# A change to a kernel

A Trainium2 kernel in raw Bass. Each change is traced through the code before it is run; then its result is given, and at the end why.

## The kernel

This version passes the check below. Parts that the changes do not touch are left out, as marked.

~~~python
import concourse.bass as bass
from concourse import mybir
P = 128
B, S, D = 16, 128, 256
H, HD = 16, 16
N = B * S
PAIRS = B // 2
E = 12
HR, HS = 3 * D, 2 * D
KC = D // P
TAU = 1.5
EPS = 1e-5
FILL = -1e30
TILES = N // P
SLOTS = (2 * N + (P - 1) * E + (E - 2)) // P
RING = 3
# ... lines 17 to 19 left out
VW = 2 * HD
ROWS = E + 2
BW = 2 * HR + D
SHARED_ROW, V_ROW = E, E + 1
C_ID, C_UP = 0, P
# ... lines 25 to 31 left out
def build(nc, x_d, ctx_d, pad_d, sub_d, wq_d, wk_d, wv_d, bq_d, bk_d, bias_d, ws1_d, ws2_d, w1_d,
# ... lines 33 to 36 left out
    vec, act, pool, pe_ = nc.vector, nc.scalar, nc.gpsimd, nc.tensor
    xn2_dram = nc.dram_tensor("xn2_dram", (N, D), f32, kind="Internal").ap()
    rows_in = nc.dram_tensor("rows_in", (SLOTS * P, D), f32, kind="Internal").ap()
# ... lines 40 to 47 left out
    def put(name, shape, dt, where=at):
        t = nc.alloc_sbuf_tensor_at(name, shape, dt, offset=where[0])
        offset_of[name] = where[0]
        where[0] += (size(shape, dt) + 31) // 32 * 32
        return t
# ... lines 53 to 55 left out
    bias_tab = put("bias_tab", [2 * ROWS, BW], f32r)
# ... lines 57 to 59 left out
    sel_v = put("sel_v", [2 * ROWS, P], f32r)
# ... lines 61 to 63 left out
    wr = put("wr", [P, KC, E], f32)
    br = put("br", [P, E], f32)
    logits = put("logits", [P, TILES, E], f32)
    xrow = put("xrow", [P, D], f32)
# ... lines 68 to 81 left out
    tab_ring = put("tab_ring", [P, SLOTS], i32)
# ... lines 83 to 100 left out
    xn2p = put("xn2p", [P, 2, D], f32, own)
    cbuf = put("cbuf", [P, 2, D], f32, own)
# ... lines 103 to 110 left out
    aTh = [put(f"aTh{i}", [P, KC, 256], f32r, low) for i in range(2)]
    aTl = [put(f"aTl{i}", [P, KC, 256], f32r, low) for i in range(2)]
# ... lines 113 to 115 left out
    v_sb = [put(f"v_sb{i}", [P, 2, H, VW], f32, low) for i in range(2)]
    prob = [put(f"prob{i}", [P, 2, 4, P], f32, low) for i in range(2)]
    probT = put("probT", [P, 2, 4, P], f32, low)
    assert low[0] <= ring_at + 2 * SLOT_W * 4, low[0] - ring_at - 2 * SLOT_W * 4
    wk1 = [work_at[0]]
    xn1 = put("xn1", [P, 2, D], f32, wk1)
    att = put("att", [P, D], f32, wk1)
    rden = put("rden", [P, H], f32, wk1)
    nmax = put("nmax", [P, 2, 4], f32, wk1)
    bqs = put("bqs", [P, 4], f32, wk1)
    bqc = put("bqc", [P, 4], f32, wk1)
# ... lines 127 to 133 stand in the diff
    pro = [offset_of["stage1"]]
    wq_raw = put("wq_raw", [P, KC, 512], f32, pro)
    wk_raw = put("wk_raw", [P, KC, 512], f32, pro)
    wv_raw = put("wv_raw", [P, KC, D], f32, pro)
# ... lines 138 to 161 left out
    slot_r = put("slot_r", [P, SLOTS], f32, rt)
    assert rt[0] <= nc.sbuf_top
    ga = [ring_at]
    gath = put("gath", [P, TILES, 2, D], f32, ga)
    ident = const[:, C_ID:C_ID + P]
    ps_s = nc.alloc_psum_tensor("ps_s", [P, 4, 512], f32)
# ... lines 168 to 173 stand in the diff
        "const_in", "x_in", "x_rest_in", "ctx_in", "wq_in", "wk_in", "wv_in"))
    bias_in, mask_in, misc_in, zero_out, shared_in = map(sem, (
# ... lines 176 to 178 left out
    scores_ready, shifted, maxed, exp_done, pt_ready, pt_copied, pv_done, normed = map(sem, (
        "scores_ready", "shifted", "maxed", "exp_done", "pt_ready", "pt_copied", "pv_done", "normed"))
    ot_copied, ot_ready = sem("ot_copied"), sem("ot_ready")
    xb_ready, xb_hi, xb_free, ln1_var, ln1_rs, ln2_var, ln2_rs, xn1_ready, xn2_ready, xn2_saved = map(sem, (
# ... lines 183 to 189 left out
    xrow_in, xt_ready, xt_hi, xt_lo = map(sem, ("xrow_in", "xt_ready", "xt_hi", "xt_lo"))
# ... lines 191 to 196 left out
    y_ready, y_done, y_out, sel_up_ready, sel_down_ready = map(sem, (
        "y_ready", "y_done", "y_out", "sel_up_ready", "sel_down_ready"))
# ... lines 199 to 205 stand in the diff
        return [s for s in PLAN[n] if (s not in "rl" or not first) and (s in "rl" or not last)]
    def before(p, n, k, first, last):
        base = len(PROJ) if first else 9 * p + 5
        return base + sum(len(steps(m, first, last)) for m in range(n)) + k
    def index_of(s, p, first, last):
        n = [s in unit for unit in PLAN].index(True)
# ... lines 212 to 220 left out
    UNITS = 4 * PAIRS
    PAIR_STEPS_END = 9 * (PAIRS - 1) + 5 + 2
    block = nc.Block()
    with block:
        @block.sync
        def _(sp):
            sp.dma_start(const[:, :], const_d).then_inc(const_in, 16)
            sp.dma_start(x_all[:, 0:4 * D].rearrange("p (t d) -> p t d", d=D),
                         x_d[0:4 * P, :].rearrange("(t p) d -> p t d", p=P)).then_inc(x_in, 16)
            sp.dma_start(cbuf[:, :, :], ctx_d[0:2 * P, :].rearrange("(t p) d -> p t d", p=P)).then_inc(ctx_in, 16)
            sp.dma_start(wq_raw[:, :, :], wq_d.rearrange("(c p) n -> p c n", p=P)).then_inc(wq_in, 16)
# ... lines 232 to 243 left out
            sp.wait_ge(xb_ready, PROJ.index("cT") + 1)
            load_ctx(1)
            def save_xn2(q):
                sp.wait_ge(xn2_ready, q + 1)
                sp.dma_start(xn2_all[:, bass.ds(q * 2 * D, 2 * D)], xn2p[:, :, :].rearrange("p t d -> p (t d)")).then_inc(xn2_saved, 16)
                sp.dma_start(xn2_dram[bass.ds(q * 2 * P, 2 * P), :].rearrange("(t p) d -> p t d", p=P),
                             xn2p[:, :, :]).then_inc(xn2_saved, 16)
            def pair(p, par, first, last):
                if not last:
                    sp.wait_ge(xb_ready, index_of("cT", p, first, last) + 1)
# ... lines 254 to 257 left out
            with sp.Fori(0, (PAIRS - 4) // 2) as i:
                pair(i * 2 + 1, 1, False, False)
                pair(i * 2 + 2, 0, False, False)
            pair(PAIRS - 3, 1, False, False)
# ... lines 262 to 287 stand in the diff
            sp.wait_ge(stored, 16 * TILES)
        @block.tensor
        def _(pe):
            def transposes(dst, src, n):
                for c in range(KC):
                    for b in range(n):
# ... lines 294 to 307 stand in the diff
                        cols = slice((2 * int(s[1]) + gg) * P, (2 * int(s[1]) + gg + 1) * P)
# ... lines 309 to 315 stand in the diff
                    for b in range(2):
# ... lines 317 to 337 stand in the diff
                b, u = n // 2, n % 2
                U = p * 4 + n
                if not (isinstance(p, int) and p == 0 and n < 2):
                    pe.wait_ge(shifted, U - 1)
                for jj in range(2):
                    j = 2 * u + jj
                    pe_.matmul(ps_s[:, j, :].rearrange("p (g t) -> p g t", g=4), ident_b[:, :],
                               mask_b[:, bass.ds(p * 2 + b, 1), :].broadcast_to([P, 4, P]), start=True, stop=False)
                for jj in range(2):
                    j = 2 * u + jj
                    for g in range(4):
                        for k in (k_hi, k_lo):
                            last = pe_.matmul(ps_s[:, j, g * P:(g + 1) * P],
                                              q_st[par][32 * j:32 * j + 32, g, b * P:(b + 1) * P],
# ... lines 352 to 376 stand in the diff
                for g in range(4):
                    last = pe_.transpose(ps_o[:, g * P:(g + 1) * P], outT[:, g * P:(g + 1) * P], ident)
                last.then_inc(ot_ready, 1)
            pe.wait_ge(consts_ready, 1)
# ... lines 381 to 387 stand in the diff
                for n in range(4):
# ... lines 389 to 412 stand in the diff
                full = 2 * (HR if routed else HS)
                if u == 0:
# ... lines 415 to 417 left out
                if not (isinstance(t, int) and t == 0):
# ... lines 419 to 433 left out
            def hid_transposes(t, u, routed):
                nch = (HR if routed else HS) // 2 // P
                pe.wait_ge(hid_done[u], t + 1)
                if not (isinstance(t, int) and t == 0):
                    pe.wait_ge(ht_lo[u], t)
                for c in range(nch):
                    last = pe_.transpose(ps_t[:, u, c * P:(c + 1) * P], hid[u][:, c * P:(c + 1) * P], ident)
                last.then_inc(ht_ready[u], 1)
            def x_transposes(t):
                pe.wait_ge(xrow_in, (t + 1) * 16)
                if not (isinstance(t, int) and t == 0):
                    pe.wait_ge(xt_lo, t)
                for c in range(KC):
                    last = pe_.transpose(ps_x[:, c * P:(c + 1) * P], xrow[:, c * P:(c + 1) * P], ident)
                last.then_inc(xt_ready, 1)
            def down(t, s, routed, place):
                nch = (HR if routed else HS) // 2 // P
                w1 = W1R if routed else W1S
                w2 = W2R if routed else W2S
                pe.wait_ge(ht_lo[0], t + 1)
                pe.wait_ge(ht_lo[1], t + 1)
                if routed:
                    pe.wait_ge(sel_down_ready, s + 1)
                if not (isinstance(t, int) and t == 0):
                    pe.wait_ge(y_done, t)
                n = 0
                for u in range(2):
                    for c in range(nch):
                        for h, off in ((hTh, 2 * w1), (hTh, 2 * w1 + w2), (hTl, 2 * w1)):
                            a = off + (u * nch + c) * D
                            pe_.matmul(ps_o[:, 0:D], h[u][:, c, :], weights(place, a, D), start=n == 0, stop=False)
                            n += 1
                sel = sel_down if routed else sel_s
                lo_col = 2 * HR if routed else 2 * HS
                pe_.matmul(ps_o[:, 0:D], sel[:, :], bias_tab[:, lo_col:lo_col + D], start=False, stop=True)\
                    .then_inc(y_ready, 1)
# ... lines 470 to 476 left out
            for j in range(TILES):
                last = pe_.matmul(ps_o[:, TILES * E:(TILES + 1) * E], ones_b[:, :], chosen[:, j, :],
                                  start=j == 0, stop=j == TILES - 1)
            last.then_inc(ranks_ready, 1)
            pe.wait_ge(rows_ready, 1)
            pe.wait_ge(xb_free, PAIR_STEPS_END + 2)
# ... lines 483 to 521 stand in the diff
        def _(sc):
            sc.dma_start(bias_raw[:, :], bias_d).then_inc(bias_in, 16)
            sc.dma_start(pad_b[:, :], pad_d.partition_broadcast(P)).then_inc(mask_in, 16)
            sc.dma_start(sub_b[:, :], sub_d).then_inc(mask_in, 16)
            sc.dma_start(bqs[:, :], bq_d).then_inc(misc_in, 16)
            sc.dma_start(bks[:, :], bk_d).then_inc(misc_in, 16)
            sc.dma_start(wr[:, :, :], wr_d.rearrange("(c p) n -> p c n", p=P)).then_inc(misc_in, 16)
            sc.dma_start(br[:, :], br_d.partition_broadcast(P)).then_inc(misc_in, 16)
            sc.wait_ge(zero_ready, 1)
            sc.dma_start(rows_in.rearrange("(s p) d -> p s d", p=P),
                         y_row[:, :].rearrange("p (o d) -> p o d", o=1).broadcast_to([P, SLOTS, D])).then_inc(zero_out, 16)
            sc.wait_ge(wq_in, 16)
            act.activation(wqh[:, :, :], wq_raw[:, :, :], ACT.Identity).then_inc(w_hi, 1)
            sc.wait_ge(wk_in, 16)
            act.activation(wkh[:, :, :], wk_raw[:, :, :], ACT.Identity).then_inc(w_hi, 1)
            sc.wait_ge(wv_in, 16)
# ... lines 538 to 601 stand in the diff
                half_w = (HR if routed else HS) // 2
                sc.wait_ge(up_ready[u], t + 1)
                if not (isinstance(t, int) and t == 0):
                    sc.wait_ge(hid_done[u], t)
                act.activation(gel[u][:, 0:half_w], ps_s[:, 2 * u + 1, 0:half_w], ACT.Gelu)\
                    .then_inc(gelu_done[u], 1)
            def hid_hi(t, u, routed):
                nch = (HR if routed else HS) // 2 // P
                sc.wait_ge(ht_ready[u], t + 1)
                if not (isinstance(t, int) and t == 0):
                    sc.wait_ge(y_ready, t)
                act.activation(hTh[u][:, 0:nch, :], ps_t[:, u, 0:nch * P].rearrange("p (c n) -> p c n", c=nch),
                               ACT.Identity).then_inc(ht_hi[u], 1)
            def x_hi(t):
                sc.wait_ge(xt_ready, t + 1)
                if not (isinstance(t, int) and t == 0):
                    sc.wait_ge(up_ready[1], t)
                act.activation(xTh[:, :, :], ps_x[:, 0:D].rearrange("p (c n) -> p c n", c=KC), ACT.Identity)\
                    .then_inc(xt_hi, 1)
            def pick_up(s):
                if not (isinstance(s, int) and s == 0):
                    sc.wait_ge(up_ready[1], s + TILES)
                act.activation(sel_up[:, :], sel_ind[:, bass.ds(s, 1)].broadcast_to([2 * ROWS, P]), ACT.Identity)\
                    .then_inc(sel_up_ready, 1)
            def pick_down(s):
                if not (isinstance(s, int) and s == 0):
# ... lines 628 to 659 stand in the diff
            def chain(ins):
                own_steps[0] += 1
# ... lines 662 to 667 left out
            for par in range(2):
                vec.memset(v_sb[par][:, :, :, HD:VW], 0.0).then_inc(mstep, 1)
# ... lines 670 to 687 left out
            def ln1_stats(pp):
                for b in range(2):
                    vec.bn_stats(bn1[:, b, :], x_all[:, bass.ds((pp * 2 + b) * D, D)]).then_inc(ln1_bn, 1)
                ve.wait_ge(ln1_bn, pp * 2 + 2)
# ... lines 692 to 695 left out
            def ln1_apply(pp):
                ve.wait_ge(ln1_rs, pp + 1)
                for b in range(2):
                    last = vec.tensor_scalar(xn1[:, b, :], x_all[:, bass.ds((pp * 2 + b) * D, D)], mv1[:, b, 0:1],
                                             rs1[:, b:b + 1], ALU.subtract, ALU.mult)
# ... lines 701 to 703 left out
            for n, (lo, raw, hi) in enumerate(((wql, wq_raw, wqh), (wkl, wk_raw, wkh), (wvl, wv_raw, wvh))):
                ve.wait_ge(w_hi, n + 1)
# ... lines 706 to 737 stand in the diff
                    ln1_apply(1)
            ve.wait_ge(mask_in, 32)
# ... lines 740 to 748 left out
            vec.tensor_scalar(mask_b[:, :, :], keep[:, :, :], -FILL, FILL, ALU.mult, ALU.add).then_inc(masks_ready, 1)
            ve.wait_ge(x_rest_in, 16)
            def softmax_shift(U, n):
                u = n % 2
                ve.wait_ge(scores_ready, U + 1)
                src = ps_s[:, 2 * u:2 * u + 2, :].rearrange("p j (g t) -> p j g t", g=4)
                if not (isinstance(U, int) and U == 0):
                    ve.wait_ge(shifted, U)
# ... lines 757 to 763 stand in the diff
            def norm(p, b):
                ve.wait_ge(ot_ready, p * 2 + b + 1)
                o = ps_o[:, :].rearrange("p (h d) -> p h d", d=VW)
# ... lines 767 to 773 left out
                vec.tensor_tensor(xs, xs, att[:, :], ALU.add).then_inc(normed, 1)
# ... lines 775 to 783 left out
            def ln2_apply(q):
# ... lines 785 to 787 left out
                for b in range(2):
                    last = vec.tensor_scalar(xn2p[:, b, :], x_all[:, bass.ds((q * 2 + b) * D, D)], mv2[:, b, 0:1],
                                             rs2[:, b:b + 1], ALU.subtract, ALU.mult)
                last.then_inc(xn2_ready, 1)
            def pair(p, par, first, last):
                for n in range(4):
# ... lines 794 to 803 stand in the diff
                        ln2_apply(p - 1)
                    if n == 1 and not last and not (isinstance(p, int) and p + 2 >= PAIRS):
# ... lines 806 to 808 left out
                    if n == 3 and not last and not (isinstance(p, int) and p + 2 >= PAIRS):
                        ve.wait_ge(xb_ready, index_of("xT", p, first, last) + 1)
                        ln1_apply(p + 2)
# ... lines 812 to 818 stand in the diff
                return a.rearrange("p (t o) -> p t o", o=1).broadcast_to(three)
            rank = const[:, C_RANK:C_RANK + E].rearrange("p (o e) -> p o e", o=1).broadcast_to(three)
            ve.wait_ge(xb_free, PAIR_STEPS_END + 2)
            chain(vec.tensor_scalar(lg[:, :, :], logits[:, :, :], 1.0 / TAU, None, ALU.mult))
# ... lines 823 to 830 left out
            vec.tensor_tensor(ex[:, :], top[:, 1, :], top[:, 0, :], ALU.subtract).then_inc(gap_ready, 1)
            vec.tensor_tensor(chosen[:, :, :], pick1[:, :, :], pick2[:, :, :], ALU.add).then_inc(chosen_ready, 1)
# ... lines 833 to 875 left out
            def hid_lo(t, u, routed):
                nch = (HR if routed else HS) // 2 // P
                ve.wait_ge(ht_hi[u], t + 1)
                vec.tensor_tensor(hTl[u][:, 0:nch, :], ps_t[:, u, 0:nch * P].rearrange("p (c n) -> p c n", c=nch),
                                  hTh[u][:, 0:nch, :].bitcast(f32), ALU.subtract).then_inc(ht_lo[u], 1)
            def x_lo(t):
                ve.wait_ge(xt_hi, t + 1)
                vec.tensor_tensor(xTl[:, :, :], ps_x[:, 0:D].rearrange("p (c n) -> p c n", c=KC),
                                  xTh[:, :, :].bitcast(f32), ALU.subtract).then_inc(xt_lo, 1)
            def y_copy(t, s, routed):
                ve.wait_ge(y_ready, t + 1)
                if routed:
                    if not (isinstance(s, int) and s == 0):
                        ve.wait_ge(y_out, 16 * s)
                    vec.tensor_copy(y_row[:, :], ps_o[:, 0:D]).then_inc(y_done, 1)
# ... lines 891 to 918 stand in the diff
                ve.wait_ge(gathered[t], 32)
                a = x_all[:, t * D:(t + 1) * D]
                for k in range(2):
                    vec.scalar_tensor_tensor(a, gath[:, t, k, :], w_top[:, k, t:t + 1], a, ALU.mult, ALU.add)\
# ... lines 923 to 925 left out
        def _(gp):
            def rstd(var_sem, out_sem, mv, ve_t, rs_t, q, step_sem):
                gp.wait_ge(var_sem, q + 1)
                pool.tensor_tensor(ve_t[:, :], mv[:, :, 1], eps[:, :], ALU.add).then_inc(step_sem, 1)
                gp.wait_ge(step_sem, q + 1)
                pool.tensor_tensor(rs_t[:, :], ve_t[:, :], half[:, :], ALU.pow).then_inc(out_sem, 1)
            def convert(src, hi_ap, lo_ap, count):
                pool.tensor_scalar(hi_ap, src, 1.0, 0.0, ALU.mult, ALU.add).then_inc(conv_hi, 1)
                gp.wait_ge(conv_hi, count)
                return pool.tensor_tensor(lo_ap, src, hi_ap.bitcast(f32), ALU.subtract)
            gp.wait_ge(consts_ready, 1)
            rstd(ln1_var, ln1_rs, mv1, ve1, rs1, 0, pstep)
            rstd(ln1_var, ln1_rs, mv1, ve1, rs1, 1, pstep)
            gp.wait_ge(shared_in, 32)
            SH = RING - 1
            convert(stage1[:, 0:W1S], ring[:, SH, 0:W1S], ring[:, SH, W1S:2 * W1S], 1)
            convert(stage2[:, 0:W2S], ring[:, SH, 2 * W1S:2 * W1S + W2S],
                    ring[:, SH, 2 * W1S + W2S:2 * W1S + 2 * W2S], 2).then_inc(converted, 1)
# ... lines 944 to 949 left out
            gp.wait_ge(converted, 1)
# ... lines 951 to 959 left out
            def expert(e):
                r = e % RING
                gp.wait_ge(raw1_in, 16 * (e + 1))
                convert(stage1[:, :], ring[:, r, 0:W1R], ring[:, r, W1R:2 * W1R], 2 * e + 3).then_inc(pconv, 1)
                gp.wait_ge(pconv, e + 1)
                if e + 1 < E:
                    load_raw1(e + 1)
                gp.wait_ge(raw2_in, 16 * (e + 1))
                convert(stage2[:, :], ring[:, r, 2 * W1R:2 * W1R + W2R], ring[:, r, 2 * W1R + W2R:], 2 * e + 4)\
                    .then_inc(converted, 1)
# ... lines 970 to 976 stand in the diff
            gp.wait_ge(rows_ready, 1)
            gp.wait_ge(zero_out, 16)
            gp.wait_ge(xn2_saved, 32 * PAIRS)
# ... lines 980 to 985 left out
            gp.wait_ge(tables_ready, 1)
            for e in range(2, E):
                if e == 2:
                    gp.wait_ge(y_done, TILES)
                else:
                    done = gp.value_load(tab_cum[0:1, e - RING:e - RING + 1], min_val=1, max_val=SLOTS + TILES)
                    gp.wait_ge(y_done, done)
                    pool.tensor_tensor(ptick[:, :], half[:, 0:1], half[:, 0:1], ALU.add)
                expert(e)
            gp.wait_ge(y_done, TILES + SLOTS)
            gp.wait_ge(y_out, 16 * SLOTS)
# ... lines 997 to 1002 left out
def kernel(**inputs):
# ... lines 1004 to 1017 left out
    bias = np.zeros((2, ROWS, BW), np.float32)
# ... lines 1019 to 1047 left out
~~~

## The check

Each version is built for the chip and then run in the instruction-level simulator with its race detector on. The run must end, and the outputs must be finite and agree with the reference within bounds. A version can fail by a data race, a semaphore race, a deadlock, NaN or inf, wrong values, a read of memory that it has not written, or a refusal by the build. The simulator fills memory that was never written with NaN and refuses most reads of bytes that still belong to an earlier tile.

## Change 1, to the kernel above

~~~diff
--- before.py
+++ after.py
@@ -127,7 +127,7 @@
     bks = put("bks", [P, 4], f32, wk1)
     xn2T = put("xn2T", [P, KC, 256], f32, wk1)
     outT = put("outT", [P, 4 * P], f32, wk1)
-    q_cut = put("q_cut", [P, 2, 256], f32r, wk1)
+    q_cut = put("q_cut", [P, 4, 256], f32r, wk1)
     sub_b = put("sub_b", [P, S], i32, wk1)
     keep_s = put("keep_s", [P, S], f32, wk1)
     assert wk1[0] <= at[0]
@@ -168,6 +168,8 @@
     ps_t = nc.alloc_psum_tensor("ps_t", [P, 2, 512], f32)
     ps_o = nc.alloc_psum_tensor("ps_o", [P, 512], f32)
     ps_x = nc.alloc_psum_tensor("ps_x", [P, 512], f32)
+    step_bank = [ps_x[:, :], ps_t[:, 1, :]]
+    assert len(step_bank) == 2
     def sem(name):
         return nc.alloc_semaphore(name)
     const_in, x_in, x_rest_in, ctx_in, wq_in, wk_in, wv_in = map(sem, (
@@ -199,7 +201,7 @@
     raw1_in, raw2_in, conv_hi, converted = map(sem, ("raw1_in", "raw2_in", "conv_hi", "converted"))
     gathered = [sem(f"gathered{t}") for t in range(TILES)]
     combined, stored = sem("combined"), sem("stored")
-    PLAN = [["cT", "v"], ["xT", "k0"], ["r", "k1", "q0"], ["l", "q1"]]
+    PLAN = [["cT", "k0"], ["v", "xT"], ["r", "k1", "q0"], ["l", "q1"]]
     PROJ = [s for unit in PLAN for s in unit if s not in "rl"]
     HI = [s for s in PROJ if s != "v"]
     def steps(n, first, last):
@@ -262,26 +264,25 @@
             save_xn2(PAIRS - 3)
             save_xn2(PAIRS - 2)
             save_xn2(PAIRS - 1)
-            def load_row(src, t, s, n):
+            def load_row(src, t, s):
                 if not (isinstance(t, int) and t == 0):
                     sp.wait_ge(xt_ready, t)
                 sp.dma_start(xrow[:, :], src[bass.ds(s * P, P), :]).then_inc(xrow_in, 16)
             sp.wait_ge(xn2_saved, 32 * PAIRS)
-            load_row(xn2_dram, 0, 0, 0)
+            load_row(xn2_dram, 0, 0)
             with sp.Fori(1, TILES) as s:
-                load_row(xn2_dram, s, s, 0)
+                load_row(xn2_dram, s, s)
             sp.wait_ge(scattered, 16 * 2 * TILES)
-            load_row(rows_in, TILES, 0, 0)
-            sp.wait_ge(xt_ready, TILES + 1)
-            sp.dma_start(xrow[:, :], rows_in[P:2 * P, :]).then_inc(xrow_in, 16)
             def store_y(s):
                 sp.wait_ge(y_done, TILES + s + 1)
                 sp.dma_start(rows_out[bass.ds(s * P, P), :], y_row[:, :]).then_inc(y_out, 16)
-            with sp.Fori(2, SLOTS) as s:
-                load_row(rows_in, s + TILES, s, 0)
-                store_y(s - 2)
-            store_y(SLOTS - 2)
-            store_y(SLOTS - 1)
+            for s in range(3):
+                load_row(rows_in, s + TILES, s)
+            with sp.Fori(3, SLOTS) as s:
+                store_y(s - 3)
+                load_row(rows_in, s + TILES, s)
+            for s in range(SLOTS - 3, SLOTS):
+                store_y(s)
             for t in range(TILES):
                 sp.wait_ge(combined, 2 * (t + 1))
                 sp.dma_start(out_d[t * P:(t + 1) * P, :], x_all[:, t * D:(t + 1) * D]).then_inc(stored, 16)
@@ -294,14 +295,17 @@
                         last = pe_.transpose(dst[:, (c * n + b) * P:(c * n + b + 1) * P],
                                              src[:, b, c * P:(c + 1) * P], ident)
                 return last
-            def step(s, pp, par, idx):
-                pe.wait_ge(xb_free, idx)
+            def step(s, pp, par, idx, bank):
+                before_it = idx - (0 if s == "k0" else 1)
+                if not (isinstance(before_it, int) and before_it <= 0):
+                    pe.wait_ge(xb_free, before_it)
+                ps = step_bank[bank]
                 if s == "xT":
                     pe.wait_ge(xn1_ready, pp + 1)
-                    last = transposes(ps_x, xn1, 2)
+                    last = transposes(ps, xn1, 2)
                 elif s == "cT":
                     pe.wait_ge(ctx_in, 16 * (pp + 1))
-                    last = transposes(ps_x, cbuf, 2)
+                    last = transposes(ps, cbuf, 2)
                 elif s[0] in "qk":
                     wh, wl, a = (wqh, wql, 0) if s[0] == "q" else (wkh, wkl, 1)
                     for gg in range(2):
@@ -309,7 +313,7 @@
                         n = 0
                         for w, t in ((wh, aTh), (wh, aTl), (wl, aTh)):
                             for c in range(KC):
-                                last = pe_.matmul(ps_x[:, gg * 256:(gg + 1) * 256], w[:, c, cols], t[a][:, c, :],
+                                last = pe_.matmul(ps[:, gg * 256:(gg + 1) * 256], w[:, c, cols], t[a][:, c, :],
                                                   start=n == 0, stop=n == 5)
                                 n += 1
                 else:
@@ -317,21 +321,22 @@
                         n = 0
                         for t, w in ((aTh, wvh), (aTh, wvl), (aTl, wvh)):
                             for c in range(KC):
-                                pe_.matmul(ps_x[:, b * D:(b + 1) * D], t[1][:, c, b * P:(b + 1) * P], w[:, c, :],
+                                pe_.matmul(ps[:, b * D:(b + 1) * D], t[1][:, c, b * P:(b + 1) * P], w[:, c, :],
                                            start=n == 0, stop=False)
                                 n += 1
-                        last = pe_.matmul(ps_x[:, b * D:(b + 1) * D], sel_v[:, :], bias_tab[:, 0:D],
+                        last = pe_.matmul(ps[:, b * D:(b + 1) * D], sel_v[:, :], bias_tab[:, 0:D],
                                           start=False, stop=True)
                 last.then_inc(xb_ready, 1)
-            def router(s, q, idx):
-                pe.wait_ge(xb_free, idx)
+            def router(s, q, idx, bank):
+                pe.wait_ge(xb_free, idx - (1 if s == "r" else 0))
+                ps = step_bank[bank]
                 if s == "r":
                     pe.wait_ge(xn2_ready, q + 1)
-                    last = transposes(ps_x, xn2p, 2)
+                    last = transposes(ps, xn2p, 2)
                 else:
                     for b in range(2):
                         for c in range(KC):
-                            last = pe_.matmul(ps_x[:, b * E:(b + 1) * E], xn2T[:, c, b * P:(b + 1) * P], wr[:, c, :],
+                            last = pe_.matmul(ps[:, b * E:(b + 1) * E], xn2T[:, c, b * P:(b + 1) * P], wr[:, c, :],
                                               start=c == 0, stop=c == KC - 1)
                 last.then_inc(xb_ready, 1)
             def scores(p, par, n):
@@ -352,25 +357,23 @@
                                               k[par][32 * j:32 * j + 32, g, b * P:(b + 1) * P],
                                               start=False, stop=g == 3 and k is k_lo)
                 last.then_inc(scores_ready, 1)
-            def prob_transposes(U, n):
+            def prob_transposes(U, n, jj):
                 pe.wait_ge(exp_done, U + 1)
-                if not (isinstance(U, int) and U == 0):
-                    pe.wait_ge(pt_copied, U)
-                for jj in range(2):
-                    for g in range(4):
-                        last = pe_.transpose(ps_t[:, jj, g * P:(g + 1) * P], prob[n % 2][:, jj, g, :], ident)
+                if not (isinstance(U, int) and U == 0 and jj == 0):
+                    pe.wait_ge(pt_copied, 2 * U + jj)
+                for g in range(4):
+                    last = pe_.transpose(ps_t[:, 0, g * P:(g + 1) * P], prob[n % 2][:, jj, g, :], ident)
                 last.then_inc(pt_ready, 1)
-            def values(U, n, par, batch):
+            def values(U, n, par, batch, jj):
                 b, u = n // 2, n % 2
-                pe.wait_ge(pt_copied, U + 1)
-                if u == 0 and not (isinstance(batch, int) and batch == 0):
+                pe.wait_ge(pt_copied, 2 * U + jj + 1)
+                if u == 0 and jj == 0 and not (isinstance(batch, int) and batch == 0):
                     pe.wait_ge(normed, batch)
-                for jj in range(2):
-                    for g in range(4):
-                        h = 4 * g + 2 * u + jj
-                        j = 2 * u + jj
-                        last = pe_.matmul(ps_o[32 * j:32 * j + VW, g * P:(g + 1) * P], v_sb[par][:, b, h, :],
-                                          probT[:, jj, g, :], start=True, stop=True)
+                for g in range(4):
+                    h = 4 * g + 2 * u + jj
+                    j = 2 * u + jj
+                    last = pe_.matmul(ps_o[32 * j:32 * j + VW, g * P:(g + 1) * P], v_sb[par][:, b, h, :],
+                                      probT[:, jj, g, :], start=True, stop=True)
                 last.then_inc(pv_done, 1)
             def out_transposes(batch):
                 pe.wait_ge(ot_copied, batch + 1)
@@ -381,7 +384,7 @@
             pe.wait_ge(w_ready, 3)
             pe.wait_ge(bias_ready, 1)
             for k, s in enumerate(PROJ):
-                step(s, 0, 0, k)
+                step(s, 0, 0, k, k % 2)
             pe.wait_ge(masks_ready, 1)
             pe.wait_ge(misc_in, 16 * 4)
             def pair(p, par, first, last):
@@ -389,24 +392,36 @@
                     if n == 0:
                         pe.wait_ge(xb_free, before(p, 0, 0, first, last))
                     scores(p, par, n)
-                    if not (first and n == 0):
-                        prob_transposes(p * 4 + n - 1, (n - 1) % 4)
-                    for k, st in enumerate(steps(n, first, last) or [None]):
-                        idx = before(p, n, k, first, last)
-                        if st in ("r", "l"):
-                            router(st, p - 1, idx)
-                        elif st:
-                            step(st, p + 1, 1 - par, idx)
-                        if k == 0 and not (first and n == 0):
-                            values(p * 4 + n - 1, (n - 1) % 4, par if n else 1 - par, p * 2 + n // 2)
-                    if n % 2 == 0 and not (first and n == 0):
-                        out_transposes(p * 2 + n // 2 - 1)
+                    rest = list(enumerate(steps(n, first, last)))
+                    prev = not (first and n == 0)
+                    pn, ppar, pbatch = (n - 1) % 4, par if n else 1 - par, p * 2 + (n - 1) // 2
+                    def next_step():
+                        if rest:
+                            k, st = rest.pop(0)
+                            idx, bank = before(p, n, k, first, last), before(par, n, k, first, last) % 2
+                            if st in ("r", "l"):
+                                router(st, p - 1, idx, bank)
+                            else:
+                                step(st, p + 1, 1 - par, idx, bank)
+                    if prev:
+                        prob_transposes(p * 4 + n - 1, pn, 0)
+                    next_step()
+                    if prev:
+                        prob_transposes(p * 4 + n - 1, pn, 1)
+                        values(p * 4 + n - 1, pn, ppar, pbatch, 0)
+                    next_step()
+                    if prev:
+                        values(p * 4 + n - 1, pn, ppar, pbatch, 1)
+                    next_step()
+                    if n % 2 == 0 and prev:
+                        out_transposes(pbatch)
             each_pair(pe, pair)
-            prob_transposes(UNITS - 1, 3)
-            values(UNITS - 1, 3, 1, B - 1)
+            for jj in range(2):
+                prob_transposes(UNITS - 1, 3, jj)
+                values(UNITS - 1, 3, 1, B - 1, jj)
             out_transposes(B - 1)
-            router("r", PAIRS - 1, PAIR_STEPS_END)
-            router("l", PAIRS - 1, PAIR_STEPS_END + 1)
+            router("r", PAIRS - 1, PAIR_STEPS_END, PAIR_STEPS_END % 2)
+            router("l", PAIRS - 1, PAIR_STEPS_END + 1, (PAIR_STEPS_END + 1) % 2)
             def up(t, s, u, routed, place):
                 half_w = (HR if routed else HS) // 2
                 w1 = W1R if routed else W1S
@@ -483,39 +498,38 @@
             pe.wait_ge(conv_hi, 1)
             pe.wait_ge(converted, 1)
             x_transposes(0)
-            def tile(t, s, routed, first, place, prev, last):
+            def tile(t, s, routed, place, prev, prev_routed=None, last=False):
+                if prev is not None:
+                    hid_transposes(t - 1, 0, prev_routed)
                 up(t, s, 0, routed, place)
-                if not first:
-                    hid_transposes(t - 1, 1, routed)
+                if prev is not None:
+                    hid_transposes(t - 1, 1, prev_routed)
                 up(t, s, 1, routed, place)
                 if not last:
                     x_transposes(t + 1)
-                if not first:
-                    down(t - 1, s - 1, routed, prev)
-                hid_transposes(t, 0, routed)
-            SH = RING - 1
-            tile(0, 0, False, True, SH, SH, False)
-            with pe.Fori(1, TILES - 1) as s:
-                tile(s, s, False, False, SH, SH, False)
-            tile(TILES - 1, TILES - 1, False, False, SH, SH, True)
-            hid_transposes(TILES - 1, 1, False)
-            down(TILES - 1, TILES - 1, False, SH)
-            def look(s):
-                place = pe.value_load(tab_ring[0:1, bass.ds(s, 1)], min_val=0, max_val=RING - 1)
+                if prev is not None:
+                    down(t - 1, s - 1, prev_routed, prev)
+            def ring_place(s):
+                return pe.value_load(tab_ring[0:1, bass.ds(s, 1)], min_val=0, max_val=RING - 1)
+            def expert_ready(s):
                 need = pe.value_load(tab_need[0:1, bass.ds(s, 1)], min_val=2, max_val=E + 1)
                 pe.wait_ge(converted, need)
-                return place
-            x_transposes(TILES)
+            SH = RING - 1
+            tile(0, 0, False, SH, None)
+            with pe.Fori(1, TILES) as s:
+                tile(s, s, False, SH, SH, False)
             pe.wait_ge(tables_ready, 1)
-            place = look(0)
-            tile(TILES, 0, True, True, place, place, False)
+            place = ring_place(0)
+            expert_ready(0)
+            tile(TILES, 0, True, place, SH, False)
             with pe.Fori(1, SLOTS - 1) as s:
-                prev = pe.value_load(tab_ring[0:1, bass.ds(s - 1, 1)], min_val=0, max_val=RING - 1)
-                place = look(s)
-                tile(s + TILES, s, True, False, place, prev, False)
-            prev = pe.value_load(tab_ring[0:1, SLOTS - 2:SLOTS - 1], min_val=0, max_val=RING - 1)
-            place = look(SLOTS - 1)
-            tile(TILES + SLOTS - 1, SLOTS - 1, True, False, place, prev, True)
+                prev, place = ring_place(s - 1), ring_place(s)
+                expert_ready(s)
+                tile(s + TILES, s, True, place, prev, True)
+            prev, place = ring_place(SLOTS - 2), ring_place(SLOTS - 1)
+            expert_ready(SLOTS - 1)
+            tile(TILES + SLOTS - 1, SLOTS - 1, True, place, prev, True, True)
+            hid_transposes(TILES + SLOTS - 1, 0, True)
             hid_transposes(TILES + SLOTS - 1, 1, True)
             down(TILES + SLOTS - 1, SLOTS - 1, True, place)
         @block.scalar
@@ -538,64 +552,79 @@
             act.activation(wvh[:, :, :], wv_raw[:, :, :], ACT.Identity).then_inc(w_hi, 1)
             sc.wait_ge(consts_ready, 1)
             sc.wait_ge(misc_in, 64)
-            def step(s, pp, par, idx):
+            def step(s, pp, par, idx, bank):
+                ps = step_bank[bank]
                 sc.wait_ge(xb_ready, idx + 1)
                 if s in ("xT", "cT"):
-                    act.activation(aTh[s == "cT"][:, :, :], ps_x[:, :].rearrange("p (c n) -> p c n", c=KC),
+                    act.activation(aTh[s == "cT"][:, :, :], ps[:, :].rearrange("p (c n) -> p c n", c=KC),
                                    ACT.Identity).then_inc(xb_hi, 1)
                 elif s[0] in "qk":
                     for gg in range(2):
                         g = 2 * int(s[1]) + gg
-                        src = ps_x[:, gg * 256:(gg + 1) * 256]
+                        src = ps[:, gg * 256:(gg + 1) * 256]
                         if s[0] == "q":
-                            last = act.activation(q_cut[:, gg, :], src, ACT.Identity, bias=bqc[:, g:g + 1],
+                            last = act.activation(q_cut[:, g, :], src, ACT.Identity, bias=bqc[:, g:g + 1],
                                                   scale=const[:, C_LOQ:C_LOQ + 1])
                         else:
                             last = act.activation(k_hi[par][:, g, :], src, ACT.Identity, bias=bks[:, g:g + 1])
                     last.then_inc(xb_hi, 1)
                 else:
                     act.activation(v_sb[par][:, :, :, 0:HD],
-                                   ps_x[:, :].rearrange("p (b h d) -> p b h d", b=2, h=H), ACT.Identity)\
+                                   ps[:, :].rearrange("p (b h d) -> p b h d", b=2, h=H), ACT.Identity)\
                         .then_inc(xb_free, 1)
-            def prob_copy(U):
-                sc.wait_ge(pt_ready, U + 1)
+            EXP_AT = 1
+            def prob_copy(U, jj):
+                sc.wait_ge(pt_ready, 2 * U + jj + 1)
                 if not (isinstance(U, int) and U == 0):
-                    sc.wait_ge(pv_done, U)
-                act.activation(probT[:, :, :, :], ps_t[:, :, :].rearrange("p j (g t) -> p j g t", g=4),
+                    sc.wait_ge(pv_done, 2 * U + jj - 1)
+                act.activation(probT[:, jj, :, :], ps_t[:, 0, :].rearrange("p (g t) -> p g t", g=4),
                                ACT.Identity).then_inc(pt_copied, 1)
             def out_copy(batch):
-                sc.wait_ge(pv_done, batch * 2 + 2)
+                sc.wait_ge(pv_done, batch * 4 + 4)
                 act.activation(outT[:, :], ps_o[:, :], ACT.Identity).then_inc(ot_copied, 1)
             def exp(U, n):
                 sc.wait_ge(shifted, U + 1)
                 act.activation(prob[n % 2][:, :, :, :], prob[n % 2][:, :, :, :], ACT.Exp, scale=1.0 / HD ** 0.5)\
                     .then_inc(exp_done, 1)
-            def router(s, idx):
+            def router(s, idx, bank):
                 if s == "r":
+                    ps = step_bank[bank]
                     sc.wait_ge(xb_ready, idx + 1)
-                    act.activation(xn2T[:, :, :], ps_x[:, :].rearrange("p (c n) -> p c n", c=KC), ACT.Identity)\
+                    act.activation(xn2T[:, :, :], ps[:, :].rearrange("p (c n) -> p c n", c=KC), ACT.Identity)\
                         .then_inc(xb_free, 1)
             for k, s in enumerate(PROJ):
-                step(s, 0, 0, k)
+                step(s, 0, 0, k, k % 2)
             def pair(p, par, first, last):
                 for n in range(4):
-                    if not (first and n == 0):
-                        prob_copy(p * 4 + n - 1)
-                    for k, s in enumerate(steps(n, first, last)):
-                        idx = before(p, n, k, first, last)
-                        if s in "rl":
-                            router(s, idx)
-                        else:
-                            step(s, p + 1, 1 - par, idx)
-                        if k == 0 and n % 2 == 0 and not (first and n == 0):
-                            out_copy(p * 2 + n // 2 - 1)
-                    if n % 2 == 0 and not steps(n, first, last):
-                        out_copy(p * 2 + n // 2 - 1)
-                    exp(p * 4 + n, n)
+                    U = p * 4 + n - 1
+                    rest = list(enumerate(steps(n, first, last)))
+                    prev = not (first and n == 0)
+                    def next_step():
+                        if rest:
+                            k, st = rest.pop(0)
+                            idx, bank = before(p, n, k, first, last), before(par, n, k, first, last) % 2
+                            if st in "rl":
+                                router(st, idx, bank)
+                            else:
+                                step(st, p + 1, 1 - par, idx, bank)
+                    if prev:
+                        prob_copy(U, 0)
+                    next_step()
+                    if prev:
+                        prob_copy(U, 1)
+                    if EXP_AT == 1:
+                        exp(p * 4 + n, n)
+                    next_step()
+                    if EXP_AT == 2:
+                        exp(p * 4 + n, n)
+                    if n % 2 == 0 and prev:
+                        out_copy(p * 2 + (n - 1) // 2)
+                    next_step()
             each_pair(sc, pair)
-            prob_copy(UNITS - 1)
+            for jj in range(2):
+                prob_copy(UNITS - 1, jj)
             out_copy(B - 1)
-            router("r", PAIR_STEPS_END)
+            router("r", PAIR_STEPS_END, PAIR_STEPS_END % 2)
             sc.wait_ge(gap_ready, 1)
             act.activation(ex[:, :], ex[:, :], ACT.Exp).then_inc(ex_ready, 1)
             def gelu(t, u, routed):
@@ -628,32 +657,32 @@
                     sc.wait_ge(y_ready, s + TILES)
                 act.activation(sel_down[:, :], sel_ind[:, bass.ds(s, 1)].broadcast_to([2 * ROWS, P]), ACT.Identity)\
                     .then_inc(sel_down_ready, 1)
-            def tile(t, s, routed, first, last):
+            def tile(t, s, routed, prev_routed=None, last=False):
+                if prev_routed is not None:
+                    hid_hi(t - 1, 0, prev_routed)
                 gelu(t, 0, routed)
-                if not first:
-                    hid_hi(t - 1, 1, routed)
+                if prev_routed is not None:
+                    hid_hi(t - 1, 1, prev_routed)
+                    if prev_routed:
+                        pick_down(s - 1)
                 gelu(t, 1, routed)
                 if not last:
+                    x_hi(t + 1)
                     if routed:
                         pick_up(s + 1)
-                    x_hi(t + 1)
-                if routed:
-                    pick_down(s)
-                hid_hi(t, 0, routed)
             x_hi(0)
-            tile(0, 0, False, True, False)
-            with sc.Fori(1, TILES - 1) as s:
-                tile(s, s, False, False, False)
-            tile(TILES - 1, TILES - 1, False, False, True)
-            hid_hi(TILES - 1, 1, False)
+            tile(0, 0, False)
+            with sc.Fori(1, TILES) as s:
+                tile(s, s, False, False)
             sc.wait_ge(tables_ready, 1)
             pick_up(0)
-            x_hi(TILES)
-            tile(TILES, 0, True, True, False)
+            tile(TILES, 0, True, False)
             with sc.Fori(1, SLOTS - 1) as s:
-                tile(s + TILES, s, True, False, False)
-            tile(TILES + SLOTS - 1, SLOTS - 1, True, False, True)
+                tile(s + TILES, s, True, True)
+            tile(TILES + SLOTS - 1, SLOTS - 1, True, True, True)
+            hid_hi(TILES + SLOTS - 1, 0, True)
             hid_hi(TILES + SLOTS - 1, 1, True)
+            pick_down(SLOTS - 1)
         @block.vector
         def _(ve):
             own_steps = [0]
@@ -706,32 +735,34 @@
                 vec.tensor_tensor(lo[:, :, :], raw[:, :, :], hi[:, :, :].bitcast(f32), ALU.subtract).then_inc(w_ready, 1)
                 if n == 0:
                     ln1_apply(0)
-            def step(s, pp, par, idx, hi_idx):
+            def step(s, pp, par, idx, hi_idx, bank):
+                ps = step_bank[bank]
                 if s in HI:
                     ve.wait_ge(xb_hi, hi_idx + 1)
                 if s in ("xT", "cT"):
                     a = int(s == "cT")
-                    vec.tensor_tensor(aTl[a][:, :, :], ps_x[:, :].rearrange("p (c n) -> p c n", c=KC),
+                    vec.tensor_tensor(aTl[a][:, :, :], ps[:, :].rearrange("p (c n) -> p c n", c=KC),
                                       aTh[a][:, :, :].bitcast(f32), ALU.subtract).then_inc(xb_free, 1)
                 elif s[0] in "qk":
                     for gg in range(2):
                         g = 2 * int(s[1]) + gg
-                        src = ps_x[:, gg * 256:(gg + 1) * 256]
+                        src = ps[:, gg * 256:(gg + 1) * 256]
                         if s[0] == "q":
                             last = vec.scalar_tensor_tensor(q_st[par][:, g, :], src, bqs[:, g:g + 1],
-                                                            q_cut[:, gg, :].bitcast(f32), ALU.add, ALU.subtract)
+                                                            q_cut[:, g, :].bitcast(f32), ALU.add, ALU.subtract)
                         else:
                             last = vec.scalar_tensor_tensor(k_lo[par][:, g, :], src, bks[:, g:g + 1],
                                                             k_hi[par][:, g, :].bitcast(f32), ALU.add, ALU.subtract)
                     last.then_inc(xb_free, 1)
-            def router(s, q, idx):
+            def router(s, q, idx, bank):
+                ps = step_bank[bank]
                 if s == "l":
                     ve.wait_ge(xb_ready, idx + 1)
-                    vec.tensor_tensor(logits[:, bass.ds(q * 2, 2), :], ps_x[:, 0:2 * E].rearrange("p (t e) -> p t e", e=E),
+                    vec.tensor_tensor(logits[:, bass.ds(q * 2, 2), :], ps[:, 0:2 * E].rearrange("p (t e) -> p t e", e=E),
                                       br[:, :].rearrange("p (o e) -> p o e", o=1).broadcast_to([P, 2, E]), ALU.add)\
                         .then_inc(xb_free, 1)
             for k, s in enumerate(PROJ):
-                step(s, 0, 0, k, HI.index(s) if s in HI else 0)
+                step(s, 0, 0, k, HI.index(s) if s in HI else 0, k % 2)
                 if s == "xT":
                     ln1_stats(1)
                     ve.wait_ge(xb_ready, k + 1)
@@ -757,7 +788,7 @@
                 vec.tensor_reduce(nmax[:, :, :], src, AX.X, ALU.max, negate=True).then_inc(maxed, 1)
                 ve.wait_ge(maxed, U + 1)
                 if not (isinstance(U, int) and U < 2):
-                    ve.wait_ge(pt_ready, U - 1)
+                    ve.wait_ge(pt_ready, 2 * (U - 1))
                 vec.tensor_tensor(prob[n % 2][:, :, :, :], src,
                                   nmax[:, :, :].rearrange("p j (g o) -> p j g o", o=1).broadcast_to([P, 2, 4, P]), ALU.add)\
                     .then_inc(shifted, 1)
@@ -794,10 +825,11 @@
                     softmax_shift(p * 4 + n, n)
                     for k, st in enumerate(steps(n, first, last) or [None]):
                         idx = before(p, n, k, first, last)
+                        bank = before(par, n, k, first, last) % 2
                         if st in ("r", "l"):
-                            router(st, p - 1, idx)
+                            router(st, p - 1, idx, bank)
                         elif st:
-                            step(st, p + 1, 1 - par, idx, (p + 1) * len(HI) + (HI.index(st) if st in HI else 0))
+                            step(st, p + 1, 1 - par, idx, (p + 1) * len(HI) + (HI.index(st) if st in HI else 0), bank)
                     if n == 0 and not first:
                         norm(p - 1, 1)
                     if n == 1 and not first:
@@ -812,7 +844,7 @@
             each_pair(ve, pair)
             norm(PAIRS - 1, 1)
             ln2_apply(PAIRS - 1)
-            router("l", PAIRS - 1, PAIR_STEPS_END + 1)
+            router("l", PAIRS - 1, PAIR_STEPS_END + 1, (PAIR_STEPS_END + 1) % 2)
             base_steps = own_steps[0]
             three = [P, TILES, E]
             def over_experts(a):
@@ -891,28 +923,26 @@
                 else:
                     a = x_all[:, bass.ds(s * D, D)]
                     vec.tensor_tensor(a, ps_o[:, 0:D], a, ALU.add).then_inc(y_done, 1)
-            def tile(t, s, routed, first, last):
+            def tile(t, s, routed, prev_routed=None, last=False):
+                if prev_routed is not None:
+                    hid_lo(t - 1, 0, prev_routed)
                 gate(t, 0, routed)
-                if not first:
-                    hid_lo(t - 1, 1, routed)
+                if prev_routed is not None:
+                    hid_lo(t - 1, 1, prev_routed)
                 gate(t, 1, routed)
                 if not last:
                     x_lo(t + 1)
-                if not first:
-                    y_copy(t - 1, s - 1, routed)
-                hid_lo(t, 0, routed)
+                if prev_routed is not None:
+                    y_copy(t - 1, s - 1 if routed == prev_routed else TILES - 1, prev_routed)
             x_lo(0)
-            tile(0, 0, False, True, False)
-            with ve.Fori(1, TILES - 1) as s:
-                tile(s, s, False, False, False)
-            tile(TILES - 1, TILES - 1, False, False, True)
-            hid_lo(TILES - 1, 1, False)
-            y_copy(TILES - 1, TILES - 1, False)
-            x_lo(TILES)
-            tile(TILES, 0, True, True, False)
+            tile(0, 0, False)
+            with ve.Fori(1, TILES) as s:
+                tile(s, s, False, False)
+            tile(TILES, 0, True, False)
             with ve.Fori(1, SLOTS - 1) as s:
-                tile(s + TILES, s, True, False, False)
-            tile(TILES + SLOTS - 1, SLOTS - 1, True, False, True)
+                tile(s + TILES, s, True, True)
+            tile(TILES + SLOTS - 1, SLOTS - 1, True, True, True)
+            hid_lo(TILES + SLOTS - 1, 0, True)
             hid_lo(TILES + SLOTS - 1, 1, True)
             y_copy(TILES + SLOTS - 1, SLOTS - 1, True)
             for t in range(TILES):
@@ -970,7 +1000,7 @@
                 gp.wait_ge(converted, e + 2)
                 if e + 1 < E:
                     load_raw2(e + 1)
-            gp.wait_ge(pv_done, UNITS)
+            gp.wait_ge(pv_done, 2 * UNITS)
             gp.wait_ge(normed, B)
             gp.wait_ge(xb_free, PAIR_STEPS_END + 2)
             expert(0)
~~~

### Trace

1. Hunks in order.
- `q_cut` grows from 2 to 4 groups, 2048 bytes per partition more.
- `step_bank` pairs `ps_x` with `ps_t[:, 1, :]`.
- `PLAN` becomes cT,k0 / v,xT / r,k1,q0 / l,q1.
- SP: three rows are loaded ahead, then store and load alternate.
- PE `step` and `router` take a bank, and their `xb_free` waits are loosened by one, except for k0 and l.
- PE `prob_transposes` and `values` go by halves `jj`, in `ps_t` bank 0; `pt_ready`, `pt_copied` and `pv_done` count two per unit.
- PE `pair` interleaves steps with halves; `tile` carries the previous tile's hidden halves across the shared/routed border.
- ACT gets the same steps, halves, `exp` place and tile order.
- DVE gets banks, a `pt_ready` threshold and tile order.
- Pool waits for `2 * UNITS`.

2. Space. `q_cut` is indexed by `g` from 0 to 3 on both ACT and DVE, which fits four groups. The assert `wk1[0] <= at[0]` guards the growth, but the sizes that decide it are left out.

3. Bank parity. Is `before(par, ...) % 2` the parity of the real index? Pair 1 has base 14 and par 1 gives 14. Pair 2 has base 23 and par 0 gives 5, both odd. Pair 7 has base 68 and par 1 gives 14, both even. The first pair's base is 7 either way. The three engines therefore agree on the bank, and the final r (70) and l (71) use banks 0 and 1.

4. Half counts. `prob_transposes(U, jj)` waits for `pt_copied` at `2 * U + jj`, which covers every earlier copy out of bank 0. `prob_copy` waits for `pv_done` at `2 * U + jj - 1`, exactly the last reader of `probT[:, jj]` (unit U-1, same jj). `softmax_shift` waits for `pt_ready` at `2 * (U - 1)`, so both halves of unit U-2 have left `prob`. `out_copy` needs `batch * 4 + 4`, two units of two halves. Pool's `2 * UNITS` matches.

5. The bank wait. A step at index `idx` reuses the bank of `idx - 2`, and PE, except for k0 and l, waits for `xb_free` at `idx - 1`. Does that value prove that step `idx - 2` has been freed? Two engines increment `xb_free`: ACT for v and r, DVE for the rest. The prologue runs cT 0, k0 1, v 2, xT 3, k1 4, q0 5, q1 6.
- cT: no wait; bank `ps_x`.
- k0: waits for 1, cT freed by DVE; bank `ps_t[:, 1, :]`.
- v: waits for `xb_free` at 1, already true; bank `ps_x`. PE runs it straight after k0.
- xT: waits for `xb_free` at 2; its bank is k0's.

6. Who may make the 2? cT's increment is certain. The second should be k0's, from DVE: `wait_ge(xb_hi, hi_idx + 1)`, then two `scalar_tensor_tensor` reads of the bank, then `.then_inc(xb_free, 1)`. ACT's increment for v needs only `sc.wait_ge(xb_ready, idx + 1)` and its own place after k0's high halves. Nothing in ACT's v waits for DVE's k0. Both become possible once ACT finishes k0's halves and PE finishes v, so they are unordered. Thus `xb_free >= 2` can be met by cT and k0, or by cT and v.

7. Does another wait before xT close that? The `xT` branch has `pe.wait_ge(xn1_ready, pp + 1)`; for pair 0, `ln1_apply(0)` runs in the weight loop before DVE's k0, so it proves nothing. PE's `w_ready` and `bias_ready` are passed before cT. The VectorE queue is FIFO, but that orders DVE's own work only. In the second case xT's transposes write `ps_t[:, 1, :]` while DVE may still read k0 there. The Trainium skill's PSUM page says a TensorE write and a VectorE access on one bank and quadrant raise a collision with no arbitration.

8. Does the steady state behave alike? In pair 1 the indices are cT 14, k0 15, v 16, xT 17. xT waits for 16, which can be the first 15 plus k0 or plus v. Between them PE waits for `shifted` at U-1, for `exp_done` and for `pt_copied`; DVE's `softmax_shift` for unit 0 precedes its k0, so none of these covers it. Likewise r (18) is freed by ACT and xT (17) by DVE, and k1 (19) waits for 18 in xT's bank: r can stand in for xT. The ambiguity recurs in every full pair.

9. The old code waited for `xb_free` at `idx`, all earlier steps freed, so at most one increment was pending and the two incrementing engines were harmless. That cover is what the change removes. k0 and l keep the full wait, so k0 reads a complete `aTl[1]` and l a complete `xn2T`.

10. Is the attention order able to hang? In unit 0, PE's k0 needs cT freed; DVE does cT after `softmax_shift`, which needs `pt_ready` of units already issued. ACT's `out_copy` follows the second step and needs `values(…, 1)`, which PE issues before its third step. No cycle appears.

11. The expert tail. Tile s needs row s+1; SP loads it after `store_y(s - 2)`, whose copy is made in tile s-1. `pick_down(s - 1)` waits for the down before it, which lies one tile back. `down(TILES - 1)` now lies inside routed tile 0, while Pool's expert 2 waits for `y_done` at `TILES`. That is safe when slot 0 belongs to expert 0 or 1, which about 4096 assignments over 12 experts make near certain. No hang is seen.

12. Forecast. The first fault met is xT's wait in the prologue: `xb_free` at 2 can be satisfied by ACT's v in place of DVE's k0, two unordered increments. It holds by structure on every run, whereas the actual overlap on k0's bank depends on timing. If the timing favours k0, the values come out right, but the race detector should still report the ambiguous wait. A semaphore race is forecast, with a PSUM data race as its next face.

Verdict before the run: it fails with a semaphore race (chance of passing: 10 in 100).

### Result

The version failed with a semaphore race.

~~~text
SemaphoreRace: Activation (I-3136) increments semaphore 130:xb_free from 2 to 3 and is not ordered after PE (I-400)'s wait for it >= 2, which can be met by DVE (I-3793) (incremented it to 2) and also by this update: on hardware the wait may pass after either.
~~~

## Trying a fix

Step 6 found this: in the message, Activation's I-3136 is v's increment of xb_free, DVE's I-3793 is k0's, and PE's I-400 is xT's wait for 2. ACT must order its increments after the preceding DVE one. Step 8's r in place of xT is the same slip.

~~~diff
--- before.py
+++ after.py
@@ -570,4 +570,5 @@
                     last.then_inc(xb_hi, 1)
                 else:
+                    sc.wait_ge(xb_free, idx)
                     act.activation(v_sb[par][:, :, :, 0:HD],
                                    ps[:, :].rearrange("p (b h d) -> p b h d", b=2, h=H), ACT.Identity)\
@@ -591,4 +592,5 @@
                     ps = step_bank[bank]
                     sc.wait_ge(xb_ready, idx + 1)
+                    sc.wait_ge(xb_free, idx)
                     act.activation(xn2T[:, :, :], ps[:, :].rearrange("p (c n) -> p c n", c=KC), ACT.Identity)\
                         .then_inc(xb_free, 1)
~~~

ACT's v and r now increment only after every earlier step is freed. DVE's xT and k1 already follow them through xb_hi, so the increments form one order and PE keeps its wait at idx - 1. The new waits could hang, but DVE frees k0 and xT before anything that needs ACT's v or r. The main risk is a hidden fault in the prob halves or the reordered expert tail. Chance of passing: 77 in 100.

The patched version passed the check.

The run confirms that ACT's wait removes the reported race without a hang; the patched version was not run on a chip. The v hunk cures it; PE keeps its wait at `idx - 1`, but ACT's v copy now waits for DVE's k0. The cause's "Step 8's r in place of xT is the same slip" is false: PE's r waits for `xn2_ready`, signalled after DVE's xT. The r hunk therefore adds no needed order, and no run tested it alone.

## Why change 1 failed

The deciding rule comes from the message and the repair: an update that could meet a wait in place of the needed one must be ordered after the wait or, as in the repair, after the needed update. The old `pe.wait_ge(xb_free, idx)` let PE issue a step only after all earlier ones were freed, so only one increment was ever pending.

A chip could be harmed (not run): if v's increment came first, xT's transposes would write `ps_t[:, 1, :]` while DVE reads k0, which the Trainium skill's PSUM page calls an unarbitrated collision.

The trace in hindsight. The forecast was right, by the right cause. Steps 5 and 6 decided it. Step 8 is false about r and where it says that no wait covers xT, though its indices hold. It missed a wait between v and xT in pair 1: `values` of unit 4 has `pe.wait_ge(normed, batch)` at 2, and DVE signals that in `norm(p - 1, 1)`, after its k0. It also missed that r waits for `xn2_ready`, which DVE signals in `ln2_apply(p - 1)` after its xT, so r cannot stand in for xT. The hazard on k0's bank therefore does not recur in the full pairs; of the pairs only the first has it, where batch 0 skips the `normed` wait. In the full pairs v's increment is still unordered with k0's, and the run stopped in the prologue, so it does not show whether the detector would report those waits too. The result settles the ambiguous wait in the prologue; no message names the r case. The PSUM overlap of steps 7 and 12 was not run, and the patched version orders it away. Step 2 rested on left-out sizes, and step 11's "near certain" on a guess about routing; the later pass suggests that neither stops the kernel.

To carry over. When a wait on a semaphore that two engines increment is loosened so that two steps may be pending, check for each wait value that the other engine's increment, where it is not needed, comes after the needed ones or after the wait.
